# Adaptive-norm transformer block: causal rotary attention and top-2 mixture of experts

A Trainium2 kernel in raw Bass, and a series of changes to it. Each change is traced through the code, then its result is given.

For each of two batches the kernel normalises and modulates `x_in`, runs eight causal attention heads with rotary position encoding, and then a feed-forward layer with eight routed experts, taken in pairs, and a shared one. `pe` does matmuls and transposes into the eight banks of `ps`, where banks 5 to 7 form a ring that `act` and `dve` empty, largely as high and low F32R parts. `pool` applies the sine half of the rotation and its sum, the softmax scaling and the spreading of routing coefficients, while `sp` loads `x_in` and stores `out_sb`. Most weights are staged once in buffers that later hold other data. Named semaphores order the engines, with thresholds computed from the batch `b`, the head-loop index `p` and the position inside a batch.

## The inputs

The reference program's inputs, by name, type and shape:

~~~text
L0_attn_x: float32 [2, 1024, 128]
L0_attn_w_aq: float32 [128, 8, 128]
L0_attn_w_ak: float32 [128, 8, 128]
L0_attn_w_av: float32 [128, 8, 128]
L0_attn_w_ao: float32 [8, 128, 128]
L0_ffn_router: float32 [128, 8]
L0_ffn_experts_gate: float32 [8, 128, 64]
L0_ffn_experts_up: float32 [8, 128, 64]
L0_ffn_experts_down: float32 [8, 64, 128]
L0_ffn_shared_gate: float32 [128, 128]
L0_ffn_shared_up: float32 [128, 128]
L0_ffn_shared_down: float32 [128, 128]
L0_c: float32 [2, 128]
L0_wmod: float32 [128, 768]
~~~

## The kernel

This version passes the check below.

~~~python
from contextlib import ExitStack
import numpy as np
import concourse.bass as bass
from concourse import mybir
F32 = mybir.dt.float32
F32R = mybir.dt.float32r
BF16 = mybir.dt.bfloat16
ALU = mybir.AluOpType
ACT = mybir.ActivationFunctionType
AX = mybir.AxisListType
P = 128
LAG = 3
RING = 3
EPS = 1e-5
ROUTE = 14
BLOCK = 512
TPB = BLOCK // P
SHIFT, SCALE, GATE = 0, 1, 2
def stage_units(n, last):
    slots = []
    for t in range(8):
        units = []
        head, tile = (n, t - LAG) if t >= LAG else (n - 1, t - LAG + 8)
        if head >= 0:
            units += [("probs", head, tile, u) for u in range(tile // TPB + 1)]
        if t == 1:
            units += [("rotated", n, 1, side) for side in (0, 1)]
        if LAG <= t < LAG + 4 and n < last:
            units += [("project", n + 1, 2 * (t - LAG) + k) for k in (0, 1)]
        if t == 7 and n < last:
            units += [("rotated", n + 1, 0, side) for side in (0, 1)]
        slots.append(units)
    return slots
def ring_plan(heads):
    units = [("project", 0, t) for t in range(8)] + [("rotated", 0, 0, side) for side in (0, 1)]
    for n in range(heads):
        for slot in stage_units(n, heads - 1):
            units += slot
    units += [("probs", heads - 1, t, u) for t in range(8 - LAG, 8) for u in range(t // TPB + 1)]
    return {unit: i for i, unit in enumerate(units)}
def build(nc, x, w_qk, w_vT, w_o, router, w_gate_up, w_down, cT, w_mod, cos_t, sin_t, causal, ident_in, out):
    B, T, M = x.shape
    H = w_qk.shape[1]
    D = w_qk.shape[2] // 2
    E = router.shape[1]
    TILES = T // P
    NBLK = T // BLOCK
    HALF = D // 2
    QKV = 3 * D
    PAIRS = w_down.shape[1]
    EPAIRS = E // 2
    SM = 1.0 / D
    assert (M, D, TILES, NBLK) == (P, P, 8, 2)
    LOOPED = (H - 2) // 2
    RI = ring_plan(H)
    RB = len(RI)
    PER = (RI[("probs", 3, 0, 0)] - RI[("probs", 1, 0, 0)])
    assert PER % RING == 0 and RB % RING == 0
    with ExitStack() as ctx:
        def sb(name, shape, dt=F32):
            return ctx.enter_context(nc.sbuf_tensor(name, shape, dt))
        def sem(name):
            return ctx.enter_context(nc.semaphore(name))
        ps = ctx.enter_context(nc.psum_tensor("ps", [P, 8, BLOCK], F32))
        OUT_BANK, RING0 = 4, 5
        wqkv = [sb(f"wqkv_{s}", [P, H, QKV], F32R) for s in ("hi", "lo")]
        wgu = [sb(f"wgu_{s}", [P, 2 * PAIRS, P], F32R) for s in ("hi", "lo")]
        wdn = [sb(f"wdn_{s}", [P, PAIRS, P], F32R) for s in ("hi", "lo")]
        router_sb = sb("router_sb", [P, E])
        cos_sb = sb("cos_sb", [P, TILES, HALF])
        sin_sb = sb("sin_sb", [P, TILES, D])
        ident = sb("ident", [P, P])
        identb = sb("identb", [P, P], BF16)
        causalb = sb("causalb", [P, P], BF16)
        c_sb = sb("c_sb", [P, B])
        csilu = sb("csilu", [P, B])
        mod_all = sb("mod_all", [P, 6, B])
        mod_sign = sb("mod_sign", [P, 2, B])
        mod_size = sb("mod_size", [P, 2, B])
        mod = sb("mod", [P, 6])
        x_in = sb("x_in", [P, TILES, M])
        x_mid = sb("x_mid", [P, TILES, M])
        stats = sb("stats", [P, TILES, 6])
        mean_sum = sb("mean_sum", [P, TILES])
        mean_gap = sb("mean_gap", [P, TILES])
        mean = sb("mean", [P, TILES])
        gap2 = sb("gap2", [P, TILES])
        squares = sb("squares", [P, TILES])
        squares2 = sb("squares2", [P, TILES])
        vareps = sb("vareps", [P, TILES])
        minus_half = sb("minus_half", [P, TILES])
        rstd = sb("rstd", [P, TILES])
        normed = sb("normed", [P, TILES, M])
        hT = sb("hT", [P, T])
        hT_hl = [sb(f"hT_{s}", [P, T], F32R) for s in ("hi", "lo")]
        q_hl = [[sb(f"q_{s}{k}", [P, T], F32R) for s in ("hi", "lo")] for k in range(2)]
        k_hl = [[sb(f"k_{s}{k}", [P, T], F32R) for s in ("hi", "lo")] for k in range(2)]
        v_hl = [[sb(f"v_{s}{k}", [P, TILES, M], F32R) for s in ("hi", "lo")] for k in range(2)]
        qk_raw = sb("qk_raw", [P, 2, 2 * D])
        cos_part = sb("cos_part", [P, 2, 2 * D])
        sin_part = sb("sin_part", [P, 2, 2 * D])
        rotated = sb("rotated", [P, TILES, 2 * D])
        probs = sb("probs", [P, 4, T])
        probsT = [[sb(f"probsT{k}_{s}", [P, TPB * (k + 1), BLOCK], F32R) for s in ("hi", "lo")] for k in range(NBLK)]
        neg_max = sb("neg_max", [P, TILES])
        row_sum = sb("row_sum", [P, TILES])
        inv_sum = sb("inv_sum", [P, TILES])
        attnT = sb("attnT", [P, T])
        lmax = sb("lmax", [P, TILES])
        lsub = sb("lsub", [P, TILES, E])
        lexp = sb("lexp", [P, TILES, E])
        lsum = sb("lsum", [P, TILES])
        linv = sb("linv", [P, TILES])
        rprob = sb("rprob", [P, TILES, E])
        rank = sb("rank", [P, TILES, E])
        top = sb("top", [P, 2, TILES])
        tie = sb("tie", [P, 2, TILES, E])
        first = sb("first", [P, 2, TILES])
        chosen = sb("chosen", [P, 2, TILES, E])
        rest = sb("rest", [P, TILES, E])
        coef = sb("coef", [P, TILES, E])
        out_sb = sb("out_sb", [P, TILES, M])
        st_qk = probs[:, 0:2, :].rearrange("p a (h d) -> p (a h) d", d=2 * D)
        st_vT = probs[:, 2, :].rearrange("p (h d) -> p h d", d=D)
        st_o = probs[:, 3, :].rearrange("p (h d) -> p h d", d=M)
        st_gu = rotated[:, 0:TILES, :].rearrange("p a d -> p (a d)")[:, 0:2 * PAIRS * P].rearrange("p (g d) -> p g d", d=P)
        st_dn = x_mid[:, 0:PAIRS, :].rearrange("p a d -> p (a d)").rearrange("p (g d) -> p g d", d=P)
        st_mod = normed[:, 0:6, :]
        causal_f = normed[:, 6, :]
        def silu_buf(i):
            return probs[:, 0, (i % 2) * BLOCK:(i % 2 + 1) * BLOCK]
        def gated_buf(i):
            return probs[:, 1, (i % 2) * BLOCK:(i % 2 + 1) * BLOCK]
        def act_buf(i):
            return probs[:, 2, (i % 2) * BLOCK:(i % 2 + 1) * BLOCK]
        def act_hl(s, i):
            return probsT[1][s][:, i, :]
        def coef_buf(i):
            return rotated[:, 2 * (i % 4):2 * (i % 4) + 2, :].rearrange("p a (t d) -> p (a t) d", d=P)
        yT = probs[:, 3, :]
        x_loaded = sem("x_loaded")
        qk_loaded = sem("qk_loaded")
        vo_loaded = sem("vo_loaded")
        mod_loaded = sem("mod_loaded")
        tables_loaded = sem("tables_loaded")
        ffn_loaded = sem("ffn_loaded")
        consts_ready = sem("consts_ready")
        c_ready = sem("c_ready")
        mod_filled = sem("mod_filled")
        mod_steps = sem("mod_steps")
        wqk_hi_ready = sem("wqk_hi_ready")
        wqk_ready = sem("wqk_ready")
        wvo_filled = sem("wvo_filled")
        wvo_hi_ready = sem("wvo_hi_ready")
        wvo_ready = sem("wvo_ready")
        wffn_hi_ready = sem("wffn_hi_ready")
        wffn_ready = sem("wffn_ready")
        mod_picked = sem("mod_picked")
        stats_ready = sem("stats_ready")
        halves_ready = sem("halves_ready")
        var_steps = sem("var_steps")
        pool_waits = sem("pool_waits")
        vareps_ready = sem("vareps_ready")
        rstd_ready = sem("rstd_ready")
        normed_ready = sem("normed_ready")
        normedT_filled = sem("normedT_filled")
        hT_ready = sem("hT_ready")
        hT_hi_ready = sem("hT_hi_ready")
        hT_lo_ready = sem("hT_lo_ready")
        ring_filled = sem("ring_filled")
        ring_hi_ready = sem("ring_hi_ready")
        ring_done = sem("ring_done")
        sin_ready = sem("sin_ready")
        rotated_ready = sem("rotated_ready")
        scores_filled = sem("scores_filled")
        max_ready = sem("max_ready")
        exp_ready = sem("exp_ready")
        inv_ready = sem("inv_ready")
        probs_ready = sem("probs_ready")
        outT_filled = sem("outT_filled")
        outT_added = sem("outT_added")
        attn_zeroed = sem("attn_zeroed")
        attn_gated = sem("attn_gated")
        attn_filled = sem("attn_filled")
        x_mid_ready = sem("x_mid_ready")
        logits_filled = sem("logits_filled")
        route_steps = sem("route_steps")
        route_exp = sem("route_exp")
        tie_ready = sem("tie_ready")
        coef_spread = sem("coef_spread")
        gate_filled = sem("gate_filled")
        up_filled = sem("up_filled")
        coefT_filled = sem("coefT_filled")
        silu_ready = sem("silu_ready")
        gated_ready = sem("gated_ready")
        act_ready = sem("act_ready")
        act_hi_ready = sem("act_hi_ready")
        act_lo_ready = sem("act_lo_ready")
        y_filled = sem("y_filled")
        yT_ready = sem("yT_ready")
        y_turned = sem("y_turned")
        out_ready = sem("out_ready")
        stored = sem("stored")
        def pos(b, p, count, per_batch, per_pair=0):
            v = b * per_batch + count
            return v if p is None else v + p * per_pair
        def by_head(n, t):
            return TILES * n + t + 1
        def wait_tile(eng, s, b, p, n, t):
            eng.wait_ge(s, pos(b, p, by_head(n, t), TILES * H, 2 * TILES))
        def wait_ring(eng, s, b, p, unit, back=0):
            eng.wait_ge(s, pos(b, p, RI[unit] + 1 - back, RB, PER))
        def bank_of(unit):
            return RING0 + RI[unit] % RING
        def score_cols(t):
            w = (t + 1) * P
            if w == BLOCK + P:
                return P, [(P, 0, 3 * P), (BLOCK, 3 * P, 2 * P)]
            return 0, [(c, c, min(BLOCK, w - c)) for c in range(0, w, BLOCK)]
        def score_pair(t):
            return ps[:, 2 * (t % 2):2 * (t % 2) + 2, :].rearrange("p a c -> p (a c)")
        def view(ap, dims, offset=0):
            return bass.AP(ap.tensor, ap.offset + offset, [ap.ap[0]] + dims)
        block = ctx.enter_context(nc.Block())
        @block.sync
        def _(sp):
            sp.dma_start(c_sb[:], cT).then_inc(mod_loaded, 16)
            sp.dma_start(st_mod, w_mod).then_inc(mod_loaded, 16)
            sp.dma_start(ident[:], ident_in).then_inc(tables_loaded, 16)
            sp.dma_start(causal_f, causal).then_inc(tables_loaded, 16)
            sp.dma_start(st_qk, w_qk).then_inc(qk_loaded, 16)
            sp.dma_start(cos_sb[:], cos_t).then_inc(tables_loaded, 16)
            sp.dma_start(sin_sb[:], sin_t).then_inc(tables_loaded, 16)
            sp.sem_inc(x_mid_ready, 1)
            sp.sem_inc(stored, 16)
            with sp.Fori(0, B) as b:
                sp.wait_ge(x_mid_ready, b * NBLK + 1)
                sp.dma_start(x_in[:], x[b].rearrange("(t p) m -> p t m", p=P)).then_inc(x_loaded, 16)
                for k in range(NBLK):
                    sp.wait_ge(out_ready, b * NBLK + k + 1)
                    sp.dma_start(out[b].rearrange("(k t p) m -> k p t m", p=P, t=TPB)[k],
                                 out_sb[:, TPB * k:TPB * (k + 1), :]).then_inc(stored, 16)
            sp.wait_ge(stored, 16 * B * NBLK + 16)
        @block.gpsimd
        def _(pool):
            pool.dma_start(st_vT, w_vT).then_inc(vo_loaded, 16)
            pool.dma_start(st_o, w_o).then_inc(vo_loaded, 16)
            pool.dma_start(st_gu, w_gate_up).then_inc(ffn_loaded, 16)
            pool.dma_start(st_dn, w_down).then_inc(ffn_loaded, 16)
            pool.dma_start(router_sb[:], router).then_inc(ffn_loaded, 16)
            pool.memset(minus_half[:], -0.5)
            for e in range(E):
                ins = pool.memset(rank[:, :, e], float(E - e))
            ins.then_inc(consts_ready, 1)
            pool.wait_ge(ffn_loaded, 48)
            pool.tensor_scalar(wgu[0][:], st_gu, 1.0, 1.0, ALU.mult, ALU.mult)
            pool.tensor_scalar(wdn[0][:], st_dn, 1.0, 1.0, ALU.mult, ALU.mult).then_inc(wffn_hi_ready, 1)
            pool.wait_ge(wffn_hi_ready, 1)
            pool.tensor_tensor(wgu[1][:], st_gu, wgu[0][:].bitcast(F32), ALU.subtract)
            pool.tensor_tensor(wdn[1][:], st_dn, wdn[0][:].bitcast(F32), ALU.subtract).then_inc(wffn_ready, 1)
            pool.wait_ge(consts_ready, 1)
            def rstd_step(i, b):
                k = 2 * b + i + 1
                pool.wait_ge(vareps_ready, k)
                pool.tensor_tensor(rstd[:], vareps[:], minus_half[:], ALU.pow).then_inc(rstd_ready, 1)
            def rotate(b, p, n, t):
                unit = ("project", n, t)
                raw = qk_raw[:, t % 2, :]
                swapped = view(raw, [[D, 2], [-HALF, 2], [1, HALF]], HALF)
                wait_ring(pool, ring_hi_ready, b, p, unit)
                pool.tensor_tensor(view(sin_part[:, t % 2, :], [[D, 2], [HALF, 2], [1, HALF]]), swapped,
                                   view(sin_sb[:, t, :], [[0, 2], [HALF, 2], [1, HALF]]), ALU.mult).then_inc(sin_ready, 1)
                wait_tile(pool, sin_ready, b, p, n, t)
                wait_ring(pool, ring_done, b, p, unit)
                pool.tensor_tensor(rotated[:, t, :], cos_part[:, t % 2, :], sin_part[:, t % 2, :],
                                   ALU.add).then_inc(rotated_ready, 1)
            def normalise(b, p, n, t):
                w = (t + 1) * P
                wait_tile(pool, inv_ready, b, p, n, t)
                pool.sem_inc(pool_waits, 1)
                pool.tensor_scalar(probs[:, t % 4, 0:w], probs[:, t % 4, 0:w], inv_sum[:, t:t + 1], 1.0,
                                   ALU.mult, ALU.mult).then_inc(probs_ready, 1)
            def stage(b, p, n, last):
                for t in range(TILES):
                    if t >= 1:
                        normalise(b, p, n, t - 1)
                    elif n > 0:
                        normalise(b, p, n - 1, TILES - 1)
                    for unit in stage_units(n, last)[t]:
                        if unit[0] == "project":
                            rotate(b, p, unit[1], unit[2])
            with pool.Fori(0, B) as b:
                rstd_step(0, b)
                for t in range(TILES):
                    rotate(b, None, 0, t)
                stage(b, None, 0, H - 1)
                with pool.Fori(0, LOOPED) as p:
                    stage(b, p, 1, H - 1)
                    stage(b, p, 2, H - 1)
                stage(b, None, H - 1, H - 1)
                normalise(b, None, H - 1, TILES - 1)
                rstd_step(1, b)
                pool.wait_ge(route_steps, pos(b, None, ROUTE, ROUTE))
                pool.sem_inc(pool_waits, 1)
                for k in range(NBLK):
                    for g in range(EPAIRS):
                        i = EPAIRS * k + g
                        if i >= 4:
                            pool.wait_ge(coefT_filled, pos(b, None, i - 3, NBLK * EPAIRS))
                            pool.sem_inc(pool_waits, 1)
                        pool.tensor_scalar(coef_buf(i).rearrange("p t (e d) -> p t e d", e=2),
                                           view(coef[:, TPB * k, 2 * g:2 * g + 2], [[E, TPB], [1, 2], [0, P // 2]]),
                                           1.0, 1.0, ALU.mult, ALU.mult).then_inc(coef_spread, 1)
        @block.scalar
        def _(act):
            act.wait_ge(mod_loaded, 32)
            act.activation(csilu[:], c_sb[:], ACT.Silu).then_inc(c_ready, 1)
            act.wait_ge(tables_loaded, 64)
            act.copy(identb[:], ident[:])
            act.copy(causalb[:], causal_f).then_inc(consts_ready, 1)
            act.wait_ge(qk_loaded, 16)
            act.copy(wqkv[0][:, :, 0:2 * D], st_qk).then_inc(wqk_hi_ready, 1)
            act.wait_ge(wvo_filled, 1)
            act.copy(wqkv[0][:, :, 2 * D:QKV], ps[:, 0:2, :].rearrange("p a (h m) -> p (a h) m", m=M)).then_inc(wvo_hi_ready, 1)
            def modulate(i, b):
                for k in range(NBLK):
                    cols = slice(BLOCK * k, BLOCK * (k + 1))
                    c = pos(b, None, NBLK * i + k + 1, 2 * NBLK)
                    act.wait_ge(normedT_filled, c)
                    act.activation(hT[:, cols], ps[:, 2 + k, :], ACT.Identity, bias=mod[:, 3 * i + SHIFT:3 * i + SHIFT + 1],
                                   scale=mod[:, 3 * i + SCALE:3 * i + SCALE + 1]).then_inc(hT_ready, 1)
                    act.wait_ge(hT_ready, c)
                    act.copy(hT_hl[0][:, cols], hT[:, cols]).then_inc(hT_hi_ready, 1)
            def exponent(b, p, n, t):
                at, _ = score_cols(t)
                w = (t + 1) * P
                wait_tile(act, max_ready, b, p, n, t)
                act.activation(probs[:, t % 4, 0:w], score_pair(t)[:, at:at + w], ACT.Exp, bias=neg_max[:, t:t + 1],
                               accum_out=row_sum[:, t:t + 1]).then_inc(exp_ready, 1)
            def take_hi(b, p, unit):
                kind, n, t = unit[:3]
                bank = ps[:, bank_of(unit), :]
                if kind == "project":
                    if (n, t) >= (0, 2):
                        m = (n, t - 2) if t >= 2 else (n - 1, t + TILES - 2)
                        wait_tile(act, sin_ready, b, p, *m)
                    wait_ring(act, ring_filled, b, p, unit)
                    act.copy(qk_raw[:, t % 2, :], bank[:, 0:2 * D])
                    act.copy(v_hl[n % 2][0][:, t, :], bank[:, 2 * D:QKV]).then_inc(ring_hi_ready, 1)
                elif kind == "rotated":
                    dst = (q_hl, k_hl)[unit[3]][n % 2][0][:, BLOCK * t:BLOCK * (t + 1)]
                    wait_ring(act, ring_filled, b, p, unit)
                    act.activation(dst, bank, ACT.Copy, scale=(SM, 1.0)[unit[3]]).then_inc(ring_hi_ready, 1)
                else:
                    j0 = TPB * unit[3]
                    k = min(TPB, t + 1 - j0)
                    wait_ring(act, ring_filled, b, p, unit)
                    act.copy(probsT[t // TPB][0][:, j0:j0 + k, P * (t % TPB):P * (t % TPB + 1)],
                             bank[:, 0:k * P].rearrange("p (j i) -> p j i", i=P)).then_inc(ring_hi_ready, 1)
            def stage(b, p, n, last):
                for t, units in enumerate(stage_units(n, last)):
                    exponent(b, p, n, t)
                    for unit in units:
                        take_hi(b, p, unit)
            with act.Fori(0, B) as b:
                act.wait_ge(mod_picked, b + 1)
                modulate(0, b)
                for t in range(TILES):
                    take_hi(b, None, ("project", 0, t))
                for side in (0, 1):
                    take_hi(b, None, ("rotated", 0, 0, side))
                stage(b, None, 0, H - 1)
                with act.Fori(0, LOOPED) as p:
                    stage(b, p, 1, H - 1)
                    stage(b, p, 2, H - 1)
                stage(b, None, H - 1, H - 1)
                for t in range(TILES - LAG, TILES):
                    for u in range(t // TPB + 1):
                        take_hi(b, None, ("probs", H - 1, t, u))
                modulate(1, b)
                act.wait_ge(route_steps, pos(b, None, 2, ROUTE))
                act.activation(lexp[:], lsub[:], ACT.Exp).then_inc(route_exp, 1)
                for k in range(NBLK):
                    for g in range(PAIRS):
                        i = PAIRS * k + g
                        c = pos(b, None, i + 1, NBLK * PAIRS)
                        act.wait_ge(gate_filled, c)
                        if i >= 2:
                            act.wait_ge(gated_ready, c - 2)
                        act.activation(silu_buf(i), ps[:, i % 2, :], ACT.Silu).then_inc(silu_ready, 1)
                        act.wait_ge(act_ready, c)
                        act.copy(act_hl(0, g), act_buf(i)).then_inc(act_hi_ready, 1)
                    act.wait_ge(y_filled, pos(b, None, k + 1, NBLK))
                    act.activation(yT[:, BLOCK * k:BLOCK * (k + 1)], ps[:, 4, :], ACT.Copy,
                                   scale=mod[:, 3 + GATE:3 + GATE + 1]).then_inc(yT_ready, 1)
        @block.vector
        def _(dve):
            dve.wait_ge(mod_filled, 1)
            dve.tensor_copy(mod_all[:], ps[:, 7, 0:6 * B].rearrange("p (k b) -> p k b", b=B)).then_inc(mod_steps, 1)
            dve.wait_ge(mod_steps, 1)
            scales = view(mod_all[:], [[3 * B, 2], [1, B]], SCALE * B)
            gates = view(mod_all[:], [[3 * B, 2], [1, B]], GATE * B)
            dve.tensor_scalar(scales, scales, 1.0, None, ALU.add).then_inc(mod_steps, 1)
            dve.tensor_scalar(mod_sign[:], gates, 0.0, 2.0, ALU.is_ge, ALU.mult).then_inc(mod_steps, 1)
            dve.scalar_tensor_tensor(mod_size[:], gates, -1.0, gates, ALU.mult, ALU.max).then_inc(mod_steps, 1)
            dve.wait_ge(mod_steps, 4)
            dve.tensor_scalar(mod_sign[:], mod_sign[:], -1.0, None, ALU.add).then_inc(mod_steps, 1)
            dve.wait_ge(mod_steps, 5)
            dve.scalar_tensor_tensor(gates, mod_size[:], 0.25, mod_sign[:], ALU.max, ALU.mult).then_inc(mod_steps, 1)
            dve.wait_ge(wqk_hi_ready, 1)
            dve.tensor_tensor(wqkv[1][:, :, 0:2 * D], st_qk, wqkv[0][:, :, 0:2 * D].bitcast(F32),
                              ALU.subtract).then_inc(wqk_ready, 1)
            dve.wait_ge(wvo_hi_ready, 1)
            dve.tensor_tensor(wqkv[1][:, :, 2 * D:QKV], ps[:, 0:2, :].rearrange("p a (h m) -> p (a h) m", m=M),
                              wqkv[0][:, :, 2 * D:QKV].bitcast(F32), ALU.subtract).then_inc(wvo_ready, 1)
            dve.wait_ge(mod_steps, 6)
            def normalise_rows(i, b, src):
                k = 2 * b + i + 1
                for t in range(TILES):
                    ins = dve.bn_stats(stats[:, t, :], src[:, t, :])
                ins.then_inc(stats_ready, 1)
                dve.wait_ge(stats_ready, k)
                dve.tensor_tensor(mean_sum[:], stats[:, :, 1], stats[:, :, 4], ALU.add)
                dve.tensor_tensor(mean_gap[:], stats[:, :, 1], stats[:, :, 4], ALU.subtract)
                dve.tensor_tensor(squares[:], stats[:, :, 2], stats[:, :, 5], ALU.add).then_inc(halves_ready, 1)
                dve.wait_ge(halves_ready, k)
                dve.tensor_scalar(mean[:], mean_sum[:], 0.5, None, ALU.mult)
                dve.scalar_tensor_tensor(gap2[:], mean_gap[:], 0.25, mean_gap[:], ALU.mult, ALU.mult)
                dve.tensor_scalar(squares2[:], squares[:], 1.0 / M, EPS, ALU.mult, ALU.add).then_inc(var_steps, 1)
                dve.wait_ge(var_steps, k)
                dve.tensor_tensor(vareps[:], gap2[:], squares2[:], ALU.add).then_inc(vareps_ready, 1)
                dve.wait_ge(rstd_ready, k)
                for t in range(TILES):
                    dve.tensor_scalar(normed[:, t, :], src[:, t, :], mean[:, t:t + 1], rstd[:, t:t + 1],
                                      ALU.subtract, ALU.mult).then_inc(normed_ready, 1)
            def hT_lo(i, b):
                for k in range(NBLK):
                    cols = slice(BLOCK * k, BLOCK * (k + 1))
                    dve.wait_ge(hT_hi_ready, pos(b, None, NBLK * i + k + 1, 2 * NBLK))
                    dve.tensor_tensor(hT_hl[1][:, cols], hT[:, cols], hT_hl[0][:, cols].bitcast(F32),
                                      ALU.subtract).then_inc(hT_lo_ready, 1)
            def row_max(b, p, n, t):
                at, _ = score_cols(t)
                wait_tile(dve, scores_filled, b, p, n, t)
                dve.tensor_reduce(neg_max[:, t:t + 1], score_pair(t)[:, at:at + (t + 1) * P], AX.X, ALU.max,
                                  negate=True).then_inc(max_ready, 1)
            def invert(b, p, n, t):
                wait_tile(dve, exp_ready, b, p, n, t)
                dve.reciprocal(inv_sum[:, t:t + 1], row_sum[:, t:t + 1]).then_inc(inv_ready, 1)
            def take_lo(b, p, unit):
                kind, n, t = unit[:3]
                bank = ps[:, bank_of(unit), :]
                if kind == "project":
                    if (n, t) >= (0, 2):
                        m = (n, t - 2) if t >= 2 else (n - 1, t + TILES - 2)
                        wait_tile(dve, rotated_ready, b, p, *m)
                    wait_ring(dve, ring_hi_ready, b, p, unit)
                    dve.tensor_tensor(view(cos_part[:, t % 2, :], [[HALF, 4], [1, HALF]]), view(bank, [[HALF, 4], [1, HALF]]),
                                      view(cos_sb[:, t, :], [[0, 4], [1, HALF]]), ALU.mult)
                    dve.tensor_tensor(v_hl[n % 2][1][:, t, :], bank[:, 2 * D:QKV], v_hl[n % 2][0][:, t, :].bitcast(F32),
                                      ALU.subtract).then_inc(ring_done, 1)
                elif kind == "rotated":
                    hi, lo = ((q_hl, k_hl)[unit[3]][n % 2][s][:, BLOCK * t:BLOCK * (t + 1)] for s in (0, 1))
                    wait_ring(dve, ring_hi_ready, b, p, unit)
                    dve.scalar_tensor_tensor(lo, bank, (SM, 1.0)[unit[3]], hi.bitcast(F32), ALU.mult,
                                             ALU.subtract).then_inc(ring_done, 1)
                else:
                    j0 = TPB * unit[3]
                    k = min(TPB, t + 1 - j0)
                    hi, lo = (probsT[t // TPB][s][:, j0:j0 + k, P * (t % TPB):P * (t % TPB + 1)] for s in (0, 1))
                    wait_ring(dve, ring_hi_ready, b, p, unit)
                    dve.tensor_tensor(lo, bank[:, 0:k * P].rearrange("p (j i) -> p j i", i=P), hi.bitcast(F32),
                                      ALU.subtract).then_inc(ring_done, 1)
            def add_out(b, p, n, k):
                part = attnT[:, BLOCK * k:BLOCK * (k + 1)]
                dve.wait_ge(outT_filled, pos(b, p, NBLK * n + k + 1, NBLK * H, 2 * NBLK))
                dve.tensor_tensor(part, part, ps[:, OUT_BANK, :], ALU.add).then_inc(outT_added, 1)
            def stage(b, p, n, last):
                for t, units in enumerate(stage_units(n, last)):
                    if t >= 1:
                        invert(b, p, n, t - 1)
                    elif n > 0:
                        invert(b, p, n - 1, TILES - 1)
                    row_max(b, p, n, t)
                    if t == 1 and n > 0:
                        add_out(b, p, n - 1, 0)
                    if t == 5 and n > 0:
                        add_out(b, p, n - 1, 1)
                    for unit in units:
                        take_lo(b, p, unit)
            def route(b):
                done = [0]
                def step(ins):
                    done[0] += 1
                    ins.then_inc(route_steps, 1)
                def after(n):
                    dve.wait_ge(route_steps, pos(b, None, n, ROUTE))
                logits = ps[:, 7, 0:TILES * E].rearrange("p (t e) -> p t e", e=E)
                def spread(a):
                    return view(a, [[1, TILES], [0, E]])
                dve.wait_ge(logits_filled, b + 1)
                step(dve.tensor_reduce(lmax[:], logits, AX.X, ALU.max))
                after(1)
                step(dve.tensor_tensor(lsub[:], logits, spread(lmax[:]), ALU.subtract))
                dve.wait_ge(route_exp, b + 1)
                step(dve.tensor_reduce(lsum[:], lexp[:], AX.X, ALU.add))
                after(3)
                step(dve.reciprocal(linv[:], lsum[:]))
                after(4)
                step(dve.tensor_tensor(rprob[:], lexp[:], spread(linv[:]), ALU.mult))
                after(5)
                left = rprob
                for r in range(2):
                    n = 5 + 4 * r
                    step(dve.tensor_reduce(top[:, r, :], left[:], AX.X, ALU.max))
                    after(n + 1)
                    dve.tensor_tensor(tie[:, r], left[:], spread(top[:, r, :]), ALU.is_equal).then_inc(tie_ready, 1)
                    dve.wait_ge(tie_ready, pos(b, None, 2 * r + 1, 4))
                    dve.tensor_tensor(tie[:, r], tie[:, r], rank[:], ALU.mult).then_inc(tie_ready, 1)
                    dve.wait_ge(tie_ready, pos(b, None, 2 * r + 2, 4))
                    step(dve.tensor_reduce(first[:, r, :], tie[:, r], AX.X, ALU.max))
                    after(n + 2)
                    step(dve.tensor_tensor(chosen[:, r], tie[:, r], spread(first[:, r, :]), ALU.is_equal))
                    after(n + 3)
                    if r == 0:
                        step(dve.scalar_tensor_tensor(rest[:], chosen[:, 0], -4.0, rprob[:], ALU.mult, ALU.add))
                        left = rest
                        after(n + 4)
                step(dve.tensor_tensor(coef[:], chosen[:, 0], chosen[:, 1], ALU.add))
                after(13)
                step(dve.tensor_tensor(coef[:], coef[:], rprob[:], ALU.mult))
                assert done[0] == ROUTE
            with dve.Fori(0, B) as b:
                dve.tensor_copy(mod[:], mod_all[:, :, bass.ds(b, 1)].rearrange("p k b -> p (k b)")).then_inc(mod_picked, 1)
                dve.memset(attnT[:], 0.0).then_inc(attn_zeroed, 1)
                dve.wait_ge(x_loaded, 16 * b + 16)
                normalise_rows(0, b, x_in)
                hT_lo(0, b)
                dve.wait_ge(attn_zeroed, b + 1)
                for t in range(TILES):
                    take_lo(b, None, ("project", 0, t))
                for side in (0, 1):
                    take_lo(b, None, ("rotated", 0, 0, side))
                stage(b, None, 0, H - 1)
                with dve.Fori(0, LOOPED) as p:
                    stage(b, p, 1, H - 1)
                    stage(b, p, 2, H - 1)
                stage(b, None, H - 1, H - 1)
                invert(b, None, H - 1, TILES - 1)
                add_out(b, None, H - 1, 0)
                for t in range(TILES - LAG, TILES):
                    for u in range(t // TPB + 1):
                        take_lo(b, None, ("probs", H - 1, t, u))
                add_out(b, None, H - 1, 1)
                dve.wait_ge(outT_added, pos(b, None, NBLK * H, NBLK * H))
                dve.tensor_scalar(attnT[:], attnT[:], mod[:, GATE:GATE + 1], None, ALU.mult).then_inc(attn_gated, 1)
                for k in range(NBLK):
                    dve.wait_ge(attn_filled, pos(b, None, k + 1, NBLK))
                    tiles = slice(TPB * k, TPB * (k + 1))
                    dve.tensor_tensor(x_mid[:, tiles, :], ps[:, k, :].rearrange("p (t m) -> p t m", m=M), x_in[:, tiles, :],
                                      ALU.add).then_inc(x_mid_ready, 1)
                dve.wait_ge(x_mid_ready, pos(b, None, NBLK + 1, NBLK))
                normalise_rows(1, b, x_mid)
                hT_lo(1, b)
                route(b)
                for k in range(NBLK):
                    for g in range(PAIRS):
                        i = PAIRS * k + g
                        c = pos(b, None, i + 1, NBLK * PAIRS)
                        routed = g < EPAIRS
                        first_out = gated_buf(i) if routed else act_buf(i)
                        dve.wait_ge(up_filled, c)
                        dve.wait_ge(silu_ready, c)
                        if i >= 2:
                            dve.wait_ge(act_hi_ready, c - 2)
                        ins = dve.tensor_tensor(first_out, silu_buf(i), ps[:, 2 + i % 2, :], ALU.mult)
                        ins.then_inc(gated_ready, 1)
                        dve.wait_ge(gated_ready, c)
                        if routed:
                            dve.wait_ge(coefT_filled, pos(b, None, EPAIRS * k + g + 1, NBLK * EPAIRS))
                            dve.tensor_tensor(act_buf(i), gated_buf(i), ps[:, 5 + i % 2, :], ALU.mult).then_inc(act_ready, 1)
                        else:
                            dve.nop().then_inc(act_ready, 1)
                        dve.wait_ge(act_hi_ready, c)
                        dve.tensor_tensor(act_hl(1, g), act_buf(i), act_hl(0, g).bitcast(F32), ALU.subtract).then_inc(act_lo_ready, 1)
                    dve.wait_ge(y_turned, pos(b, None, k + 1, NBLK))
                    tiles = slice(TPB * k, TPB * (k + 1))
                    if k == 0:
                        dve.wait_ge(stored, b * 16 * NBLK + 16)
                    dve.tensor_tensor(out_sb[:, tiles, :], ps[:, 7, :].rearrange("p (t m) -> p t m", m=M), x_mid[:, tiles, :],
                                      ALU.add).then_inc(out_ready, 1)
        @block.tensor
        def _(pe):
            pe.wait_ge(c_ready, 1)
            for k in range(6):
                ins = pe.matmul(ps[:, 7, k * B:(k + 1) * B], st_mod[:, k, :], csilu[:], start=(k == 0), stop=(k == 5),
                                skip_group_check=True)
            ins.then_inc(mod_filled, 1)
            pe.wait_ge(vo_loaded, 32)
            for h in range(H):
                ins = pe.matmul(ps[:, h // 4, M * (h % 4):M * (h % 4 + 1)], st_vT[:, h, :], st_o[:, h, :], start=True, stop=True)
            ins.then_inc(wvo_filled, 1)
            pe.wait_ge(consts_ready, 2)
            pe.wait_ge(wffn_ready, 1)
            def product(dst, left, right, lcols, rcols, first=True, last=True, check=False):
                ins = None
                for k, (a, c) in enumerate(((0, 0), (0, 1), (1, 0))):
                    ins = pe.matmul(dst, lcols(left[a]), rcols(right[c]), start=first and k == 0, stop=last and k == 2,
                                    skip_group_check=check)
                return ins
            def turn_normed(i, b):
                for k in range(NBLK):
                    for t in range(TPB * k, TPB * (k + 1)):
                        pe.wait_ge(normed_ready, pos(b, None, TILES * i + t + 1, 2 * TILES))
                        ins = pe.transpose(ps[:, 2 + k, P * (t % TPB):P * (t % TPB + 1)], normed[:, t, :], ident[:])
                    ins.then_inc(normedT_filled, 1)
            def fill(b, p, unit):
                kind, n, t = unit[:3]
                bank = ps[:, bank_of(unit), :]
                if RI[unit] >= RING:
                    wait_ring(pe, ring_done, b, p, unit, back=RING)
                if kind == "project":
                    head = n if p is None else 2 * p + n
                    ins = product(bank[:, 0:QKV], hT_hl, wqkv, lambda a: a[:, P * t:P * (t + 1)], lambda a: a[:, head, :])
                elif kind == "rotated":
                    wait_tile(pe, rotated_ready, b, p, n, TPB * t + TPB - 1)
                    for j in range(TPB):
                        ins = pe.transpose(bank[:, P * j:P * (j + 1)], rotated[:, TPB * t + j, D * unit[3]:D * (unit[3] + 1)], ident[:])
                else:
                    j0 = TPB * unit[3]
                    wait_tile(pe, probs_ready, b, p, n, t)
                    for j in range(j0, min(j0 + TPB, t + 1)):
                        ins = pe.transpose(bank[:, P * (j - j0):P * (j - j0 + 1)], probs[:, t % 4, P * j:P * (j + 1)], ident[:])
                ins.then_inc(ring_filled, 1)
            def scores(b, p, n, t):
                at, pieces = score_cols(t)
                if (n, t) >= (0, 2):
                    m = (n, t - 2) if t >= 2 else (n - 1, t + TILES - 2)
                    wait_tile(pe, exp_ready, b, p, *m)
                if t % TPB == 0:
                    wait_ring(pe, ring_done, b, p, ("rotated", n, t // TPB, 1))
                pair = score_pair(t)
                for i, (dst, src, w) in enumerate(pieces):
                    product(pair[:, dst:dst + w], q_hl[n % 2], k_hl[n % 2], lambda a: a[:, P * t:P * (t + 1)],
                            lambda a: a[:, src:src + w], last=(i < len(pieces) - 1))
                end = at + (t + 1) * P
                pe.matmul(pair[:, end - P:end], identb[:], causalb[:], start=False, stop=True).then_inc(scores_filled, 1)
            def attend(b, p, n, k, j0, j1):
                count = NBLK * n + k
                if j0 == 0:
                    if count >= 1:
                        pe.wait_ge(outT_added, pos(b, p, count, NBLK * H, 2 * NBLK))
                    t = TPB * (k + 1) - 1
                    wait_ring(pe, ring_done, b, p, ("probs", n, t, t // TPB))
                for j in range(j0, j1):
                    c0 = P * max(0, j - TPB * k)
                    ins = product(ps[:, OUT_BANK, c0:BLOCK], v_hl[n % 2], probsT[k], lambda a: a[:, j, :],
                                  lambda a: a[:, j, c0:BLOCK], first=(j == 0), last=(j == TPB * (k + 1) - 1))
                if j1 == TPB * (k + 1):
                    ins.then_inc(outT_filled, 1)
            def stage(b, p, n, last):
                for t, units in enumerate(stage_units(n, last)):
                    scores(b, p, n, t)
                    for unit in units:
                        if unit[0] == "probs":
                            fill(b, p, unit)
                    if n > 0 and t in (LAG, LAG + 1):
                        attend(b, p, n - 1, 1, TPB * (t - LAG), TPB * (t - LAG + 1))
                    for unit in units:
                        if unit[0] != "probs":
                            fill(b, p, unit)
                    if t == TILES - 1:
                        attend(b, p, n, 0, 0, TPB)
            with pe.Fori(0, B) as b:
                turn_normed(0, b)
                pe.wait_ge(wqk_ready, 1)
                pe.wait_ge(wvo_ready, 1)
                for t in range(TILES):
                    if t % TPB == 0:
                        pe.wait_ge(hT_lo_ready, pos(b, None, t // TPB + 1, 2 * NBLK))
                    fill(b, None, ("project", 0, t))
                for side in (0, 1):
                    fill(b, None, ("rotated", 0, 0, side))
                stage(b, None, 0, H - 1)
                with pe.Fori(0, LOOPED) as p:
                    stage(b, p, 1, H - 1)
                    stage(b, p, 2, H - 1)
                stage(b, None, H - 1, H - 1)
                for t in range(TILES - LAG, TILES):
                    for u in range(t // TPB + 1):
                        fill(b, None, ("probs", H - 1, t, u))
                attend(b, None, H - 1, 1, 0, 2 * TPB)
                pe.wait_ge(attn_gated, b + 1)
                for t in range(TILES):
                    ins = pe.transpose(ps[:, t // TPB, P * (t % TPB):P * (t % TPB + 1)], attnT[:, P * t:P * (t + 1)], ident[:])
                    if t % TPB == TPB - 1:
                        ins.then_inc(attn_filled, 1)
                turn_normed(1, b)
                for t in range(TILES):
                    if t % TPB == 0:
                        pe.wait_ge(hT_ready, pos(b, None, NBLK + t // TPB + 1, 2 * NBLK))
                    ins = pe.matmul(ps[:, 7, E * t:E * (t + 1)], hT[:, P * t:P * (t + 1)], router_sb[:], start=(t == 0),
                                    stop=(t == TILES - 1), skip_group_check=True)
                ins.then_inc(logits_filled, 1)
                def down(k, g):
                    i = PAIRS * k + g
                    if g == 0 and k > 0:
                        pe.wait_ge(yT_ready, pos(b, None, k, NBLK))
                    pe.wait_ge(act_lo_ready, pos(b, None, i + 1, NBLK * PAIRS))
                    ins = product(ps[:, 4, :], wdn, [act_hl(0, g), act_hl(1, g)], lambda a: a[:, g, :], lambda a: a,
                                  first=(g == 0), last=(g == PAIRS - 1))
                    if g == PAIRS - 1:
                        ins.then_inc(y_filled, 1)
                def turn_out(k):
                    pe.wait_ge(yT_ready, pos(b, None, k + 1, NBLK))
                    if k > 0:
                        pe.wait_ge(out_ready, pos(b, None, k, NBLK))
                    for t in range(TPB):
                        ins = pe.transpose(ps[:, 7, P * t:P * (t + 1)], yT[:, BLOCK * k + P * t:BLOCK * k + P * (t + 1)], ident[:])
                    ins.then_inc(y_turned, 1)
                for k in range(NBLK):
                    cols = slice(BLOCK * k, BLOCK * (k + 1))
                    pe.wait_ge(hT_lo_ready, pos(b, None, NBLK + k + 1, 2 * NBLK))
                    for g in range(PAIRS):
                        i = PAIRS * k + g
                        c = pos(b, None, i + 1, NBLK * PAIRS)
                        if i >= 2:
                            pe.wait_ge(silu_ready, c - 2)
                        product(ps[:, i % 2, :], wgu, hT_hl, lambda a: a[:, 2 * g, :], lambda a: a[:, cols]).then_inc(gate_filled, 1)
                        if i >= 2:
                            pe.wait_ge(gated_ready, c - 2)
                        product(ps[:, 2 + i % 2, :], wgu, hT_hl, lambda a: a[:, 2 * g + 1, :], lambda a: a[:, cols]).then_inc(up_filled, 1)
                        if g < EPAIRS:
                            pe.wait_ge(coef_spread, pos(b, None, EPAIRS * k + g + 1, NBLK * EPAIRS))
                            if i >= 2:
                                pe.wait_ge(act_ready, c - 2)
                            for t in range(TPB):
                                ins = pe.transpose(ps[:, 5 + i % 2, P * t:P * (t + 1)], coef_buf(EPAIRS * k + g)[:, t, :], ident[:])
                            ins.then_inc(coefT_filled, 1)
                        if g >= 1:
                            down(k, g - 1)
                    down(k, PAIRS - 1)
                    turn_out(k)
_OUT = (2, 1024, 128)
def kernel(**inputs):
    import concourse.bacc as _bacc
    from concourse.bass_utils import run_bass_kernel_spmd as _run
    a = {k: np.asarray(v) for k, v in inputs.items()}
    M, H, D = a["L0_attn_w_aq"].shape
    T = a["L0_attn_x"].shape[1]
    E = a["L0_ffn_router"].shape[1]
    half = D // 2
    freqs = np.power(np.float32(10000.0), -np.arange(half, dtype=np.float32) / np.float32(half)).astype(np.float32)
    radians = (np.arange(T, dtype=np.float32)[:, None] * freqs[None, :]).astype(np.float64)
    cos, sin = np.cos(radians).astype(np.float32), np.sin(radians).astype(np.float32)
    def by_tile(m):
        return m.reshape(T // P, P, m.shape[1]).transpose(1, 0, 2)
    gate, up = a["L0_ffn_experts_gate"], a["L0_ffn_experts_up"]
    pairs = [w for g in range(E // 2) for w in (np.concatenate([gate[2 * g], gate[2 * g + 1]], 1),
                                                np.concatenate([up[2 * g], up[2 * g + 1]], 1))]
    pairs += [a["L0_ffn_shared_gate"], a["L0_ffn_shared_up"]]
    down = a["L0_ffn_experts_down"]
    downs = [np.concatenate([down[2 * g], down[2 * g + 1]], 0) for g in range(E // 2)] + [a["L0_ffn_shared_down"]]
    arrays = {
        "x": a["L0_attn_x"],
        "w_qk": np.concatenate([a["L0_attn_w_aq"], a["L0_attn_w_ak"]], 2),
        "w_vT": a["L0_attn_w_av"].transpose(2, 1, 0),
        "w_o": a["L0_attn_w_ao"].transpose(1, 0, 2),
        "router": a["L0_ffn_router"],
        "w_gate_up": np.stack(pairs, 1),
        "w_down": np.stack(downs, 1),
        "cT": a["L0_c"].T,
        "w_mod": a["L0_wmod"].reshape(M, 6, M),
        "cos_t": by_tile(cos),
        "sin_t": by_tile(np.concatenate([-sin, sin], 1)),
        "causal": np.where(np.arange(P)[None, :] > np.arange(P)[:, None], np.float32(-1e30), np.float32(0)),
        "ident_in": np.eye(P, dtype=np.float32),
    }
    nc = _bacc.Bacc("TRN2", target_bir_lowering=False, num_devices=1)
    fed, aps = {}, []
    for name, arr in arrays.items():
        arr = np.ascontiguousarray(arr)
        fed[f"in_{name}"] = arr
        aps.append(nc.dram_tensor(f"in_{name}", arr.shape, mybir.dt.from_np(arr.dtype), kind="ExternalInput").ap())
    aps.append(nc.dram_tensor("out_dram", _OUT, F32, kind="ExternalOutput").ap())
    build(nc, *aps)
    r = _run(nc, [fed], core_ids=[0])
    return r.results[0]["out_dram"]
~~~

## The check

Each version is built for the chip and then run in the instruction-level simulator with its race detector on. The run must end, and the outputs must be finite and agree with the reference within bounds. A version can fail by a data race (a PSUM bank conflict among them), a semaphore race, a deadlock, NaN or inf, wrong values, a read of memory that it has not written, or a refusal by the build. The simulator fills memory that was never written with NaN and refuses most reads of bytes that still belong to an earlier tile.

## Change 1, to the kernel above

~~~diff
--- before.py
+++ after.py
@@ -586,7 +586,7 @@
                     dve.wait_ge(y_turned, pos(b, None, k + 1, NBLK))
                     tiles = slice(TPB * k, TPB * (k + 1))
                     if k == 0:
-                        dve.wait_ge(stored, b * 16 * NBLK + 16)
+                        dve.wait_ge(stored, b * 16 * NBLK)
                     dve.tensor_tensor(out_sb[:, tiles, :], ps[:, 7, :].rearrange("p (t m) -> p t m", m=M), x_mid[:, tiles, :],
                                       ALU.add).then_inc(out_ready, 1)
         @block.tensor
~~~

The change lowers by 16 the count of `stored` that `dve` waits for before it writes `out_sb` at `k == 0` of each batch. Two things are to be checked: whether both stores of the previous batch have finished reading `out_sb` before `dve` writes it again, and whether the new threshold fits a `stored` count that starts with `sp.sem_inc(stored, 16)`.

In each trip `sp` starts one load of `x_in` and then two stores of `out_sb`, so the load for `b = 1` follows both stores of `b = 0` on the SP queue. All three have 128 partitions as slowest dimension and use all 16 DMA engines. Before `dve` writes `out_sb` in `b = 1` it passes `dve.wait_ge(x_loaded, 16 * b + 16)`, that is 32, which needs this load complete on every engine. The Trainium skill's page "DMA: Bandwidth & Descriptors" states that an engine's semaphore increment lands only after all earlier writes of that engine. Both stores have therefore read `out_sb` and landed.

The new threshold is 0 for `b = 0`, when `out_sb` has no earlier store, and 32 for `b = 1`. The initial 16 and two stores of 16 make `stored` 48 by the time `x_loaded` is 32. The next increment of `stored` needs `out_ready` at 3, which the write behind this wait raises. The wait meets a settled count, and the order on `out_sb` comes from `x_loaded`.

Verdict: it passes the check.

Result: the version passed the check.

## Change 2, on top of change 1

~~~diff
--- before.py
+++ after.py
@@ -231,16 +231,14 @@
             sp.dma_start(st_qk, w_qk).then_inc(qk_loaded, 16)
             sp.dma_start(cos_sb[:], cos_t).then_inc(tables_loaded, 16)
             sp.dma_start(sin_sb[:], sin_t).then_inc(tables_loaded, 16)
-            sp.sem_inc(x_mid_ready, 1)
-            sp.sem_inc(stored, 16)
             with sp.Fori(0, B) as b:
-                sp.wait_ge(x_mid_ready, b * NBLK + 1)
+                sp.wait_ge(x_mid_ready, b * NBLK)
                 sp.dma_start(x_in[:], x[b].rearrange("(t p) m -> p t m", p=P)).then_inc(x_loaded, 16)
                 for k in range(NBLK):
                     sp.wait_ge(out_ready, b * NBLK + k + 1)
                     sp.dma_start(out[b].rearrange("(k t p) m -> k p t m", p=P, t=TPB)[k],
                                  out_sb[:, TPB * k:TPB * (k + 1), :]).then_inc(stored, 16)
-            sp.wait_ge(stored, 16 * B * NBLK + 16)
+            sp.wait_ge(stored, 16 * B * NBLK)
         @block.gpsimd
         def _(pool):
             pool.dma_start(st_vT, w_vT).then_inc(vo_loaded, 16)
@@ -277,7 +275,6 @@
             def normalise(b, p, n, t):
                 w = (t + 1) * P
                 wait_tile(pool, inv_ready, b, p, n, t)
-                pool.sem_inc(pool_waits, 1)
                 pool.tensor_scalar(probs[:, t % 4, 0:w], probs[:, t % 4, 0:w], inv_sum[:, t:t + 1], 1.0,
                                    ALU.mult, ALU.mult).then_inc(probs_ready, 1)
             def stage(b, p, n, last):
@@ -301,7 +298,6 @@
                 normalise(b, None, H - 1, TILES - 1)
                 rstd_step(1, b)
                 pool.wait_ge(route_steps, pos(b, None, ROUTE, ROUTE))
-                pool.sem_inc(pool_waits, 1)
                 for k in range(NBLK):
                     for g in range(EPAIRS):
                         i = EPAIRS * k + g
@@ -363,7 +359,8 @@
                     for unit in units:
                         take_hi(b, p, unit)
             with act.Fori(0, B) as b:
-                act.wait_ge(mod_picked, b + 1)
+                if True:
+                    act.wait_ge(mod_picked, b + 1)
                 modulate(0, b)
                 for t in range(TILES):
                     take_hi(b, None, ("project", 0, t))
@@ -559,7 +556,7 @@
                     tiles = slice(TPB * k, TPB * (k + 1))
                     dve.tensor_tensor(x_mid[:, tiles, :], ps[:, k, :].rearrange("p (t m) -> p t m", m=M), x_in[:, tiles, :],
                                       ALU.add).then_inc(x_mid_ready, 1)
-                dve.wait_ge(x_mid_ready, pos(b, None, NBLK + 1, NBLK))
+                dve.wait_ge(x_mid_ready, pos(b, None, NBLK, NBLK))
                 normalise_rows(1, b, x_mid)
                 hT_lo(1, b)
                 route(b)
~~~

The change removes the initial increments of `x_mid_ready` and `stored`, lowers three waits to match, drops two `pool_waits` increments and puts the `mod_picked` wait under `if True:`. Two things are to be checked: whether every wait on `x_mid_ready` and `stored` now counts exactly the events it needs, and whether `normalise` on `pool` still reads `probs` and `inv_sum` only after `inv_ready`.

`x_mid_ready` now rises only by the two adds into `x_mid` per batch. `sp` waits for 0 and then 2, so the second load of `x_in` follows both adds of batch 0, the last readers of `x_in`. `dve` waits for 2 and then 4, its own batch's adds. The rise to 3 needs `x_loaded` at 32, hence the second load.

`stored` now rises by 16 per store. At `k == 0` `dve` waits for 0 and then 32, both stores of batch 0; the next rise needs `out_ready` at 3, which `dve` gives after this wait. The final wait is 64, all four stores. Each wait counts exactly its events.

`normalise` waits for `inv_ready` at `64b + 8n + t + 1`, plus 16 per `p`; head 3 tile 0 gives 8 + 1 + 16 = 25. That is the increment of `dve.reciprocal` writing column `t` of `inv_sum`. The reciprocal waits for the same count of `exp_ready`, raised by the `Exp` that writes `probs`. Both inputs are ready, and no engine waits on `pool_waits`.

Verdict: it passes the check.

Result: the version passed the check.

## Change 3, on top of change 1

~~~diff
--- before.py
+++ after.py
@@ -240,7 +240,7 @@
                     sp.wait_ge(out_ready, b * NBLK + k + 1)
                     sp.dma_start(out[b].rearrange("(k t p) m -> k p t m", p=P, t=TPB)[k],
                                  out_sb[:, TPB * k:TPB * (k + 1), :]).then_inc(stored, 16)
-            sp.wait_ge(stored, 16 * B * NBLK + 16)
+            sp.wait_ge(stored, 16 * B * NBLK)
         @block.gpsimd
         def _(pool):
             pool.dma_start(st_vT, w_vT).then_inc(vo_loaded, 16)
@@ -327,7 +327,7 @@
                     cols = slice(BLOCK * k, BLOCK * (k + 1))
                     c = pos(b, None, NBLK * i + k + 1, 2 * NBLK)
                     act.wait_ge(normedT_filled, c)
-                    act.activation(hT[:, cols], ps[:, 2 + k, :], ACT.Identity, bias=mod[:, 3 * i + SHIFT:3 * i + SHIFT + 1],
+                    act.activation(hT[:, cols], ps[:, 5 + k, :], ACT.Identity, bias=mod[:, 3 * i + SHIFT:3 * i + SHIFT + 1],
                                    scale=mod[:, 3 * i + SCALE:3 * i + SCALE + 1]).then_inc(hT_ready, 1)
                     act.wait_ge(hT_ready, c)
                     act.copy(hT_hl[0][:, cols], hT[:, cols]).then_inc(hT_hi_ready, 1)
@@ -363,7 +363,8 @@
                     for unit in units:
                         take_hi(b, p, unit)
             with act.Fori(0, B) as b:
-                act.wait_ge(mod_picked, b + 1)
+                if True:
+                    act.wait_ge(mod_picked, b + 1)
                 modulate(0, b)
                 for t in range(TILES):
                     take_hi(b, None, ("project", 0, t))
~~~

The change lowers the final `stored` wait by 16, makes `modulate` read `ps` bank `5 + k`, and puts the `mod_picked` wait under `if True:`. Two things are to be checked: whether the last store of `out_sb` has landed when the final `sp` wait passes, and whether the bank `modulate` reads is the one `turn_normed` filled before `normedT_filled`.

`stored` gets 16 from `sp.sem_inc(stored, 16)` and 16 from each of four stores, 80 in all. The final wait asks for 64, which is 48 from before batch 1 plus 16 of the 32 increments its two stores make. One of these stores can still be in flight when it passes, which is a fault at the end of the program.

`turn_normed` puts its transposes in `ps[:, 2 + k, ...]`, banks 2 and 3, and then raises `normedT_filled`. `modulate(0, b)` waits for that count and reads `ps[:, 5 + k, :]`, bank 5 first. In batch 0 `pe` has by then written the first 12 columns of bank 7, banks 0 and 1 for the product of `st_vT` and `st_o`, and bank 2, and may be writing bank 3.

The first writer of bank 5 is `fill` for `("project", 0, 0)`. It stands behind `hT_lo_ready`, which needs `hT_hi_ready`, which `act` raises after this very activation. The activation reads PSUM that has never been written, long before any store is issued, so this fault is met first.

Verdict: it reads memory that it has not written, or goes out of bounds.

Result: the version read memory that it had not written, or went out of bounds.

~~~text
RuntimeError: Attempt to read data for psum tensor ps (id: 1) accessed memory that's uninitialized
~~~

## Change 4, on top of change 2

~~~diff
--- before.py
+++ after.py
@@ -124,7 +124,7 @@
         st_vT = probs[:, 2, :].rearrange("p (h d) -> p h d", d=D)
         st_o = probs[:, 3, :].rearrange("p (h d) -> p h d", d=M)
         st_gu = rotated[:, 0:TILES, :].rearrange("p a d -> p (a d)")[:, 0:2 * PAIRS * P].rearrange("p (g d) -> p g d", d=P)
-        st_dn = x_mid[:, 0:PAIRS, :].rearrange("p a d -> p (a d)").rearrange("p (g d) -> p g d", d=P)
+        st_dn = attnT[:, 0:PAIRS * P].rearrange("p (g d) -> p g d", d=P)
         st_mod = normed[:, 0:6, :]
         causal_f = normed[:, 6, :]
         def silu_buf(i):
@@ -275,6 +275,7 @@
             def normalise(b, p, n, t):
                 w = (t + 1) * P
                 wait_tile(pool, inv_ready, b, p, n, t)
+                pool.sem_inc(pool_waits, 1)
                 pool.tensor_scalar(probs[:, t % 4, 0:w], probs[:, t % 4, 0:w], inv_sum[:, t:t + 1], 1.0,
                                    ALU.mult, ALU.mult).then_inc(probs_ready, 1)
             def stage(b, p, n, last):
@@ -298,6 +299,7 @@
                 normalise(b, None, H - 1, TILES - 1)
                 rstd_step(1, b)
                 pool.wait_ge(route_steps, pos(b, None, ROUTE, ROUTE))
+                pool.sem_inc(pool_waits, 1)
                 for k in range(NBLK):
                     for g in range(EPAIRS):
                         i = EPAIRS * k + g
@@ -323,7 +325,7 @@
                     cols = slice(BLOCK * k, BLOCK * (k + 1))
                     c = pos(b, None, NBLK * i + k + 1, 2 * NBLK)
                     act.wait_ge(normedT_filled, c)
-                    act.activation(hT[:, cols], ps[:, 2 + k, :], ACT.Identity, bias=mod[:, 3 * i + SHIFT:3 * i + SHIFT + 1],
+                    act.activation(hT[:, cols], ps[:, 5 + k, :], ACT.Identity, bias=mod[:, 3 * i + SHIFT:3 * i + SHIFT + 1],
                                    scale=mod[:, 3 * i + SCALE:3 * i + SCALE + 1]).then_inc(hT_ready, 1)
                     act.wait_ge(hT_ready, c)
                     act.copy(hT_hl[0][:, cols], hT[:, cols]).then_inc(hT_hi_ready, 1)
@@ -609,7 +611,7 @@
                 for k in range(NBLK):
                     for t in range(TPB * k, TPB * (k + 1)):
                         pe.wait_ge(normed_ready, pos(b, None, TILES * i + t + 1, 2 * TILES))
-                        ins = pe.transpose(ps[:, 2 + k, P * (t % TPB):P * (t % TPB + 1)], normed[:, t, :], ident[:])
+                        ins = pe.transpose(ps[:, 5 + k, P * (t % TPB):P * (t % TPB + 1)], normed[:, t, :], ident[:])
                     ins.then_inc(normedT_filled, 1)
             def fill(b, p, unit):
                 kind, n, t = unit[:3]
~~~

The change stages `w_down` in `attnT` instead of `x_mid`, moves the transposes of `normed` to banks `5 + k`, and restores two `pool_waits` increments. Two things are to be checked: whether `pool` has finished reading `st_dn` before `dve` clears `attnT`, and whether `modulate` has finished reading each of banks 5 and 6 before `fill` writes a `project` unit there.

`pool` loads `w_down` into `st_dn`, now the first 640 columns of `attnT`. After `pool.wait_ge(ffn_loaded, 48)` it reads `st_dn` for `wdn[0]` and again for `wdn[1]`, which raises `wffn_ready`. `dve` clears the buffer with `dve.memset(attnT[:], 0.0)` at the head of the batch loop. Its waits up to there are `mod_filled`, `mod_steps`, `wqk_hi_ready` and `wvo_hi_ready`. Behind these, `pool` appears only through `vo_loaded`, whose two transfers head its stream. `wffn_ready` holds `pe`, and `pe` waits for it after raising `wvo_filled`. In batch 0 the memset is unordered against the reads of `st_dn` and can zero `w_down` before `wdn` is formed.

The banks hold a second fault. `project` tile 0 fills bank 5 behind `hT_lo_ready` at 1, which follows `modulate`'s read of bank 5. Tile 1 fills bank 6 with `t % TPB` at 1 and `RI` at 1, below `RING`, so both waits are skipped while `act` may still read bank 6. `fill` needs `hT_lo`, which `dve` reaches after the memset, so `attnT` is met first.

Verdict: it fails with a data race.

Result: the version failed with a data race.

~~~text
RaceCondition: Single-core race (core 0)
WRITE(attnT) without proper synchronization with prior op READ(attnT) which is Pool instruction #23, but this WRITE is only synchronized with Pool instructions through #4.
Prior Instruction I-108 :  PL TensorTensor out=[dt.float32r@wdn_lo_set:[[640, 128], [1, 640]]] in=[dt.float32@attnT_set:[[1024, 128], [1, 640]], dt.float32@wdn_hi_set:[[640, 128], [1, 640]]] op=AluOpType.subtract  update:S[wffn_ready]++1
Current Instruction I-1559 : DVE Memset out=[dt.float32@attnT_set:[[1024, 128], [1, 1024]]] mode=Const constant=0  update:S[attn_zeroed]++1
~~~

## Change 5, to the kernel above

This one passes the check and is taken as given; later changes start from it.

~~~diff
--- before.py
+++ after.py
@@ -363,7 +363,8 @@
                     for unit in units:
                         take_hi(b, p, unit)
             with act.Fori(0, B) as b:
-                act.wait_ge(mod_picked, b + 1)
+                if True:
+                    act.wait_ge(mod_picked, b + 1)
                 modulate(0, b)
                 for t in range(TILES):
                     take_hi(b, None, ("project", 0, t))
~~~

## Change 6, on top of change 5

~~~diff
--- before.py
+++ after.py
@@ -240,7 +240,7 @@
                     sp.wait_ge(out_ready, b * NBLK + k + 1)
                     sp.dma_start(out[b].rearrange("(k t p) m -> k p t m", p=P, t=TPB)[k],
                                  out_sb[:, TPB * k:TPB * (k + 1), :]).then_inc(stored, 16)
-            sp.wait_ge(stored, 16 * B * NBLK + 16)
+            sp.wait_ge(stored, 16 * B * NBLK)
         @block.gpsimd
         def _(pool):
             pool.dma_start(st_vT, w_vT).then_inc(vo_loaded, 16)
~~~

The change lowers the last `sp` wait on `stored` from `16 * B * NBLK + 16` to `16 * B * NBLK`. Two things are to be checked: whether all `B * NBLK` stores of `out_sb` have landed when that wait passes, given every increment of `stored`, and whether the `dve` wait on `stored` still keeps `out_sb` intact until the earlier batch is stored.

`stored` gets 16 from `sp.sem_inc(stored, 16)` and 16 from each of `B * NBLK` = 4 stores, 80 in all. It stands at 48 when batch 1 begins to write `out_sb`. `sp` then issues the store for `k = 0` behind `out_ready` at 3 and the store for `k = 1` behind `out_ready` at 4, and goes straight to the final wait, which now asks for 64. That is 48 plus 16 of the 32 increments still to come. The 16 of the first store alone reach it with the second in flight. The Trainium skill's page "DMA: Bandwidth & Descriptors" warns that two transfers in flight on one semaphore fill each other's count. The wait can therefore pass after either store.

The `dve` wait is `b * 16 * NBLK + 16`, which is 16 for `b = 0`, met by the initial increment, and 48 for `b = 1`, the initial 16 plus both stores of batch 0. `out_sb` stays intact there.

The fault lies at the end: the program can finish while tiles 4 to 7 of batch 1 are still on their way to `out`.

Verdict: it fails with a semaphore race.

Result: the version failed with a semaphore race.

~~~text
SemaphoreRace: SP (I-4326) waits for semaphore $162 stored >= 64, which can be met by SP (I-77) (incremented it to 64) and also by SP (I-85) (incremented it to 80): on hardware the wait may pass after either.
~~~
